# A change to a kernel

A Trainium2 kernel in raw Bass. Each change is traced through the code before it is run; then its result is given, and at the end why.

## The inputs

From the reference program:

~~~python
kernel_name = 'mk_flamingo_gated_d4_seqx_r8_60f9cd'
~~~

The reference program's inputs, by name, type and shape:

~~~text
x: float32 [16, 128, 256]
ctx_1024: float32 [16, 128, 128]
fside_BxSx2_0: float32 [16, 128, 2]
mask_BxS2_bf1: bool [16, 128]
g_xattn: float32 [4]
g_ffn: float32 [4]
L0_xattn_Wq: float32 [256, 256]
L0_xattn_Wkv: float32 [128, 512]
L0_xattn_Wout: float32 [256, 256]
L0_xattn_bout: float32 [256]
L0_ffn_w1: float32 [704, 256]
L0_ffn_w2: float32 [256, 704]
L0_ffn_w3: float32 [704, 256]
L1_xattn_Wq: float32 [256, 2048]
L1_xattn_Wk: float32 [128, 1024]
L1_xattn_Wv: float32 [128, 1024]
L1_xattn_Wo: float32 [2048, 256]
L1_ffn_ln1_w: float32 [256]
L1_ffn_ln2_w: float32 [256]
L1_ffn_Wq: float32 [256, 256]
L1_ffn_Wk: float32 [256, 256]
L1_ffn_Wv: float32 [256, 256]
L1_ffn_Wo: float32 [256, 256]
L1_ffn_A: float32 [256, 16]
L1_ffn_B: float32 [16, 1024]
L1_ffn_W_in_base: float32 [1024, 256]
L1_ffn_W_up_base: float32 [1024, 256]
L1_ffn_W_down: float32 [256, 1024]
L2_xattn_Wq: float32 [256, 2048]
L2_xattn_Wk: float32 [128, 2048]
L2_xattn_Wv: float32 [128, 2048]
L2_xattn_Wo: float32 [2048, 256]
L2_xattn_gq: float32 [128]
L2_xattn_gk: float32 [128]
L2_ffn_w_gate: float32 [1024, 256]
L2_ffn_w_up: float32 [1024, 256]
L2_ffn_w_down: float32 [256, 1024]
L3_xattn_Wq: float32 [256, 256]
L3_xattn_bq: float32 [256]
L3_xattn_Wk: float32 [128, 256]
L3_xattn_bk: float32 [256]
L3_xattn_Wv: float32 [128, 256]
L3_xattn_bv: float32 [256]
L3_xattn_Wkv_dca: float32 [128, 512]
L3_xattn_bkv_dca: float32 [512]
L3_xattn_qn_w: float32 [16]
L3_xattn_qn_b: float32 [16]
L3_xattn_kn_w: float32 [16]
L3_xattn_kn_b: float32 [16]
L3_xattn_kn_dca_w: float32 [16]
L3_xattn_kn_dca_b: float32 [16]
L3_xattn_Wo: float32 [256, 256]
L3_xattn_bo: float32 [256]
L3_ffn_router_w: float32 [256, 8]
L3_ffn_w1: float32 [8, 256, 1024]
L3_ffn_w2: float32 [8, 512, 256]
L3_ffn_w_gate: float32 [256, 1024]
L3_ffn_w_up: float32 [256, 1024]
L3_ffn_w_down: float32 [1024, 256]
~~~

## The kernel

This version passes the check below. Parts that the changes do not touch are left out, as marked.

~~~python
from contextlib import ExitStack
import numpy as np
import concourse.bass as bass
from concourse import mybir
ALU = mybir.AluOpType
ACT = mybir.ActivationFunctionType
F32 = mybir.dt.float32
BF16 = mybir.dt.bfloat16
F32R = mybir.dt.float32r
U8 = mybir.dt.uint8
AX = mybir.AxisListType.X
BATCH, TOK, DIM, CDIM = 16, 128, 256, 128
P = 128
KD = DIM // P
GROUP = 4
TURNS = BATCH // GROUP
# ... lines 17 to 43 left out
class Count:
    def __init__(self, sem):
        self.sem, self.base, self.per, self.turns = sem, 1, 0, 0
    def begin(self, per, turns=TURNS):
        self.base += self.per * self.turns
        self.per, self.turns = per, turns
    def at(self, i, n):
        return i * self.per + (self.base + n)
def build(nc, stop, x_in, ctxT_in, pos_in, mrow_in, mcol_in, gates_in, weights, wo_in, experts_in, out):
    with ExitStack() as ctx:
        def sb(name, shape, dt=F32):
            return ctx.enter_context(nc.sbuf_tensor(name, shape, dt))
        def count(name):
            return Count(ctx.enter_context(nc.semaphore(name)))
        X = sb("X", [P, BATCH, DIM])
        XNT = sb("XNT", [P, KD, BATCH * TOK])
        WREG = [sb(f"WREG{r}", [P, max(WIDTH[r::2])]) for r in range(2)]
        TG = sb("TG", [P, 8])
        SINCOS = sb("SINCOS", [P, 2, BATCH, 4])
        MCOL = sb("MCOL", [P, BATCH])
        IDENT = sb("IDENT", [P, P])
# ... lines 65 to 71 left out
        STAT = sb("STAT", [P, 256])
        PS = [ctx.enter_context(nc.psum_tensor(f"PS{b}", [P, 512], F32)) for b in range(8)]
        PSB = [b[:, :].bitcast(BF16) for b in PS]
        w_loaded = [count(f"w_loaded{s}") for s in range(len(LAYOUT))]
        inputs_loaded = count("inputs_loaded")
        stored = count("stored")
        dve_step, act_step, pool_step = count("dve_step"), count("act_step"), count("pool_step")
        rstd_in, rstd_out = count("rstd_in"), count("rstd_out")
        xn_ready, xnT_ps, xnT_sb = count("xn_ready"), count("xnT_ps"), count("xnT_sb")
        copied = count("copied")
        ctx_loaded = count("ctx_loaded")
        qk_ps, v_ps, qk_pad, qkT_ps, qkT_sb, v_sb = (count(n) for n in ("qk_ps", "v_ps", "qk_pad", "qkT_ps", "qkT_sb", "v_sb"))
        s_ps, s_sub, p_exp, p_norm, pT_ps, pT_sb, av_ps = (count(n) for n in ("s_ps", "s_sub", "p_exp", "p_norm", "pT_ps", "pT_sb", "av_ps"))
# ... lines 85 to 91 stand in the diff
        wo_loaded = [count("wo_loaded0"), count("wo_loaded1")]
        x_hi, x_lo, w_hi, w_lo = (count(n) for n in ("x_hi", "x_lo", "w_hi", "w_lo"))
        raw_loaded = [count("raw_loaded0"), count("raw_loaded1")]
        q_ps, qT_sb = count("q_ps"), count("qT_sb")
# ... lines 96 to 100 left out
        def apart(eng):
            eng.memset(STAT[:, 255:256], 0.0)
# ... lines 103 to 110 left out
            def link(self, ins):
                self.step(ins)
                self.settle()
# ... lines 114 to 129 left out
        def begin(turns, **per):
            for name, n in per.items():
                named[name].begin(n, turns)
        named = dict(dve_step=dve_step, act_step=act_step, pool_step=pool_step, rstd_in=rstd_in, rstd_out=rstd_out,
                     xn_ready=xn_ready, xnT_ps=xnT_ps, xnT_sb=xnT_sb, copied=copied, qk_ps=qk_ps, v_ps=v_ps,
# ... lines 135 to 141 stand in the diff
            begin(1, dve_step=STEPS, act_step=STEPS, pool_step=STEPS, p_exp=1, s_sub=1)
            T1, QP = tile("angles", [P, 256]), tile("raw", [P, 1024])
            ang = T1[:, 0:128].rearrange("p (c b f) -> p c b f", c=2, b=BATCH)
            turn = T1[:, 128:256].rearrange("p (c b f) -> p c b f", c=2, b=BATCH)
            pos = QP[:, 0:BATCH * 2].rearrange("p (b a) -> p b a", a=2)
            mcol8 = tile("mcol8", [P, BATCH], U8)[:, :]
            with nc.Block() as block:
                @block.sync
                def _(sp):
# ... lines 151 to 153 left out
                    sp.dma_start(X[:, :, :], x_in).then_inc(inputs_loaded.sem, 16)
# ... lines 155 to 194 left out
                def _(act):
                    act.wait_ge(s_sub.sem, s_sub.at(0, 1))
                    nc.scalar.activation(SINCOS[:, :, :, :], ang, ACT.Sin).then_inc(act_step.sem, 1)
                    nc.scalar.activation(TG[:, :], QP[:, 512:520], ACT.Tanh).then_inc(p_exp.sem, 1)
                    act.wait_ge(p_exp.sem, p_exp.at(0, 1))
                    act.sem_inc(act_step.sem, STEPS - 1)
        def norm_block(prefetch, kind="plain", tg=None):
            begin(TURNS, dve_step=STEPS, rstd_in=1 + (kind == "rms"), rstd_out=1 + (kind == "rms"), xn_ready=1,
                  xnT_ps=KD, xnT_sb=KD)
            XN, SQ = tile("xn", [P, GROUP, DIM]), tile("sq", [P, GROUP, DIM])
# ... lines 205 to 209 left out
            with nc.Block() as block:
# ... lines 211 to 215 left out
                def _(dve):
                    with dve.Fori(0, TURNS) as i:
# ... lines 218 to 225 left out
                        dve.tensor_scalar(var, mv[:, :, 1], 1e-5, None, ALU.add).then_inc(rstd_in.sem, 1)
# ... lines 227 to 235 left out
                        if kind == "rms":
                            ch.settle()
                            for b in range(GROUP):
                                ch.step(dve.tensor_tensor_reduce(SQ[:, b, :], XN[:, b, :], XN[:, b, :], 1.0, 0.0,
                                                                 ALU.mult, ALU.add, aux[:, b:b + 1]))
                                xb = X[:, bass.ds(i * GROUP + b, 1), :].rearrange("p a d -> p (a d)")
# ... lines 242 to 244 left out
                            dve.tensor_scalar(var, aux, 1.0 / DIM, 1e-6, ALU.mult, ALU.add).then_inc(rstd_in.sem, 1)
# ... lines 246 to 263 left out
                def _(pool):
                    with pool.Fori(0, TURNS) as i:
                        for n in range(1 + (kind == "rms")):
                            pool.wait_ge(rstd_in.sem, rstd_in.at(i, n + 1))
# ... lines 268 to 278 left out
                def _(act):
                    dst = XQT if kind == "quant" else XNT
                    with act.Fori(0, TURNS) as i:
                        for k in range(KD):
                            act.wait_ge(xnT_ps.sem, xnT_ps.at(i, k + 1))
                            act.copy(dst[:, k, bass.ds(i * GT, GT)], PS[k][:, :]).then_inc(xnT_sb.sem, 1)
        def small_attention(s, tg, NH, HD, kind, prefetch=None, MODT=None):
            seg, causal = kind == "dca", kind == "causal"
            SL = 4 * HD
            PER = P // SL
            NS = NH // 4
# ... lines 290 to 293 left out
            OFF = dict(project=-9, heads=-8, turn=-4, value=-1, score=0, pad_max=NS - 1, turn_max=NS,
                       score_t=NS + 1, av=NS + 3, attended=2 * NS + 3, turn_out=2 * NS + 4, out=2 * NS + 5,
                       add=2 * NS + 6, mod=2 * NS + 7)
            LASTP = BATCH - 1 + OFF["mod"] // NS
            FIRSTP = OFF["project"] // NS
            LOOP0 = 3
            LOOPS = (BATCH + FIRSTP - LOOP0) // 3
            S_BANK = (0, 0) if seg else (0, 1)
            begin(BATCH, copied=1, ctx_loaded=0 if causal else 16 * len(segs), qk_ps=1, v_ps=1, qk_pad=1, qkT_ps=4,
                  qkT_sb=4, v_sb=1, s_ps=NS, s_max=NS, m_pad=1, mT_ps=2, mT_sb=2, st_ps=NS, p_exp=NS, av_ps=NS,
# ... lines 304 to 310 stand in the diff
                qp, kp = tile("qp", [P, 3, NH, SL], F32R), tile("kp", [P, 3, NH, SL], F32R)
                qT, kT, qM = (tile(n, [P, 3, 8, TOK], F32R) for n in ("qT", "kT", "qM"))
                vs = tile("vs", [P, 3, NH, V])
                pT = tile("pT", [P, 2, 512])
                prod = None if causal else tile("prod", [P, 4, NH * HD // 2])
# ... lines 316 to 322 left out
                aT = tile("aT", [P, KD, TOK]) if causal else None
                vbias = tile("vbias", [P, DIM]) if seg else None
                obias = None if causal else tile("obias", [P, DIM])
                wq, wo = wk(s, "wq", KD), wk(s, "wo", KD)
                def slot_ops(beta, u):
                    for stage, count_ in STAGES:
                        for n in range(count_):
# ... lines 330 to 337 stand in the diff
                        if start_of_period:
                            start_of_period(beta)
                        for u in range(NS):
                            for stage, back, n in slot_ops(beta, u):
                                if stage not in stages:
                                    continue
                                if isinstance(beta, int) and not 0 <= beta - back < BATCH:
                                    continue
                                stages[stage](beta - back, n, (phase - back) % 3)
# ... lines 347 to 356 left out
                def _(sp):
                    if prefetch is not None:
                        load_weights(sp, prefetch)
                    if not causal:
                        sp.wait_ge(pool_step.sem, pool_step.at(0, 1))
                        def load(b, r, again):
# ... lines 363 to 366 left out
                            for a, (lo, hi) in enumerate(segs):
                                sp.dma_start(cs[:, r, a, lo:hi], ctxT_in[:, bass.ds(b, 1), lo:hi].rearrange("p b t -> p (b t)"))\
# ... lines 369 to 373 left out
                                load(i * 3 + r, r, True)
                        load(BATCH - 1, 0, True)
                @block.gpsimd
# ... lines 377 to 384 stand in the diff
                        pool.tensor_scalar(obias[:, :], w(s, "bo"), TG[:, tg:tg + 1], None, ALU.mult).then_inc(gained.sem, 1)
                        pool.wait_ge(gained.sem, gained.at(0, 2))
                    def copy(b, r, again):
                        if again:
                            pool.wait_ge(v_ps.sem, v_ps.at(b - 3, 1))
                        if not causal:
                            xb = X[:, bass.ds(b, 1), :].rearrange("p a d -> p (a d)")
                            pool.tensor_tensor(xb, xb, obias[:, :], ALU.add)
                        src = XNT[:, :, bass.ds(b * TOK, TOK)]
                        pool.tensor_copy(xs[:, r, :, :], src).then_inc(copied.sem, 1)
                    def head_rstd(b):
                        for n in range(2):
                            pool.wait_ge(rstd_in.sem, rstd_in.at(b, n + 1))
# ... lines 398 to 414 left out
                def _(pe):
                    pe.wait_ge(w_loaded[s].sem, 32)
                    if causal:
                        pe.wait_ge(gained.sem, gained.at(0, 1))
# ... lines 419 to 428 left out
                    def project(b, n, r):
# ... lines 430 to 432 left out
                        if not (isinstance(b, int) and b == 0):
                            pe.wait_ge(qk_pad.sem, qk_pad.at(b - 1, 1))
# ... lines 435 to 438 left out
                    def value(b, n, r):
                        before = OFF["add"] // NS + 1
                        if not (isinstance(b, int) and b < before):
                            pe.wait_ge(x_done.sem, x_done.at(b - before, 1))
                            if causal:
                                pe.wait_ge(qT_sb.sem, qT_sb.at(b - before, 1))
                        if not (isinstance(b, int) and b == 0):
                            pe.wait_ge(v_sb.sem, v_sb.at(b - 1, 1))
# ... lines 447 to 453 left out
                    def turn(b, n, r):
                        if n == 0:
                            pe.wait_ge(qk_pad.sem, qk_pad.at(b, 1))
                        if NS == 4 and n < 2:
                            if not (isinstance(b, int) and b < 2):
                                pe.wait_ge(mT_sb.sem, mT_sb.at(b - 2, n + 1))
                            elif n:
                                pe.wait_ge(qkT_sb.sem, qkT_sb.at(b, n))
                        elif n == 0:
                            if not (isinstance(b, int) and b < 2):
                                pe.wait_ge(mT_sb.sem, mT_sb.at(b - 2, 2))
# ... lines 465 to 473 left out
                    def turn_max(b, n, r):
                        if n == 0:
                            pe.wait_ge(m_pad.sem, m_pad.at(b, 1))
# ... lines 477 to 481 left out
                        else:
                            pe.wait_ge(mT_sb.sem, mT_sb.at(b, 1))
# ... lines 484 to 487 left out
                        ins.then_inc(mT_ps.sem, 1)
                    def score(b, u, r):
# ... lines 490 to 493 left out
                        if u >= d:
                            pe.wait_ge(s_max.sem, s_max.at(b, u - d + 1))
                        elif not (isinstance(b, int) and b == 0):
                            pe.wait_ge(s_max.sem, s_max.at(b - 1, NS + u - d + 1))
# ... lines 498 to 507 left out
                    def score_t(b, u, r):
                        j, half = u % PER, u // PER
                        pe.wait_ge(mT_sb.sem, mT_sb.at(b, half + 1))
                        if u >= 2:
                            pe.wait_ge(p_exp.sem, p_exp.at(b, u - 1))
                        elif not (isinstance(b, int) and b == 0):
                            pe.wait_ge(p_exp.sem, p_exp.at(b - 1, NS + u - 1))
# ... lines 515 to 524 left out
                    def av(b, u, r):
                        j, half = u % PER, u // PER
                        pe.wait_ge(p_exp.sem, p_exp.at(b, u + 1))
                        if u == 0:
                            pe.wait_ge(v_sb.sem, v_sb.at(b, 1))
# ... lines 530 to 539 left out
                    def turn_out(b, n, r):
                        pe.wait_ge(o_tok.sem, o_tok.at(b, 1))
                        ahead = OFF["turn_out"] // NS
                        if not isinstance(b, int) or b + ahead < BATCH:
                            pe.wait_ge(v_sb.sem, v_sb.at(b + ahead, 1))
                        elif b + ahead == BATCH:
                            pe.wait_ge(v_sb.sem, v_sb.at(BATCH - 1, 1))
                        if not (isinstance(b, int) and b == 0):
                            pe.wait_ge(x_done.sem, x_done.at(b - 1, 1))
# ... lines 549 to 553 left out
                    def out_(b, n, r):
# ... lines 555 to 564 left out
                        ins.then_inc(out_ps.sem, 1)
                    def mod(b, n, r):
                        pe.wait_ge(x_done.sem, x_done.at(b, 1))
                        a = wk(s, "a", KD)
                        for c in range(KD):
                            ins = pe.matmul(PS[7][0:16, 0:TOK], a[:, c, :], aT[:, c, :], start=(c == 0), stop=(c == KD - 1))
                        ins.then_inc(q_ps.sem, 1)
                    run(pe, dict(score=score, score_t=score_t, av=av, turn=turn, turn_max=turn_max, turn_out=turn_out,
# ... lines 573 to 578 stand in the diff
                        for r in range(3):
                            dve.tensor_copy(kp[:, r, :, MR:MR + NM], w(s, "segc").unsqueeze(1).broadcast_to([P, NH, NM]))
                        for r in range(3):
                            for a in range(2):
                                ins = dve.tensor_copy(vs[:, r, :, a * (HD + 1) + HD],
                                                      w(s, "segc")[:, 2 * a:2 * a + 1].broadcast_to([P, NH]))
                        ins = dve.tensor_tensor(vbias[:, :], w(s, "bv"), w(s, "bvd"), ALU.add)
                        ins.then_inc(gained.sem, 1)
                    else:
                        for r in range(3):
                            ins = dve.tensor_copy(kp[:, r, :, MR:MR + NM], ONES[:, 0:NM].unsqueeze(1).broadcast_to([P, NH, NM]))
                        if not causal:
                            ins.then_inc(gained.sem, 1)
                    if causal:
# ... lines 593 to 600 left out
                        ins.then_inc(gained.sem, 1)
                    dve.wait_ge(gained.sem, gained.at(0, 1 if causal else 2))
# ... lines 603 to 613 left out
                    def heads(b, n, r):
# ... lines 615 to 637 left out
                        else:
                            if n < 2:
# ... lines 640 to 649 left out
                                dve.tensor_scalar(hvar[:, n, :], mean, 1.0 / HD, 1e-6, ALU.mult, ALU.add).then_inc(rstd_in.sem, 1)
# ... lines 651 to 660 left out
                        if n == 2:
                            if not (isinstance(b, int) and b < 3):
                                dve.wait_ge(mT_ps.sem, mT_ps.at(b - 3, 2))
# ... lines 664 to 666 left out
                            dve.sem_inc(qk_pad.sem, 1)
                    def score(b, u, r):
# ... lines 669 to 678 left out
                        ins.then_inc(s_max.sem, 1)
                    def pad_max(b, n, r):
                        ch = chain[0]
                        ch.settle()
                        dve.wait_ge(s_max.sem, s_max.at(b, NS))
# ... lines 684 to 691 left out
                        dve.sem_inc(m_pad.sem, 1)
                    def attended(b, n, r):
                        ch = chain[0]
                        dve.wait_ge(av_ps.sem, av_ps.at(b, NS))
                        if not (isinstance(b, int) and b == 0):
                            dve.wait_ge(oT_ps.sem, oT_ps.at(b - 1, 1))
                        if seg:
# ... lines 699 to 711 left out
                            dve.tensor_tensor(otok[:, 0, :], otok[:, 0, :], vbias[:, :], ALU.add).then_inc(o_tok.sem, 1)
# ... lines 713 to 717 left out
                    def add(b, n, r):
                        dve.wait_ge(out_ps.sem, out_ps.at(b, 1))
                        src = PS[7][:, DIM:2 * DIM]
                        if causal:
                            if not (isinstance(b, int) and b == 0):
                                dve.wait_ge(q_ps.sem, q_ps.at(b - 1, 1))
                            dve.tensor_copy(aT[:, :, :].rearrange("p c t -> p (c t)"), src).then_inc(x_done.sem, 1)
                            return
                        xb = X[:, bass.ds(b, 1), :].rearrange("p a d -> p (a d)")
                        dve.scalar_tensor_tensor(out=xb, in0=src, scalar=TG[:, tg:tg + 1], in1=xb,
                                                 op0=ALU.mult, op1=ALU.add).then_inc(x_done.sem, 1)
# ... lines 729 to 734 left out
                def _(act):
                    act.wait_ge(pool_step.sem, pool_step.at(0, 1))
                    def turn(b, n, r):
                        act.wait_ge(qkT_ps.sem, qkT_ps.at(b, n + 1))
                        dst = (qT, kT)[n // 2][:, r, 4 * (n % 2):4 * (n % 2) + 4, :].rearrange("p n t -> p (n t)")
                        act.copy(dst, PS[5][:, :]).then_inc(qkT_sb.sem, 1)
                    def turn_max(b, n, r):
                        act.wait_ge(mT_ps.sem, mT_ps.at(b, n + 1))
                        act.copy(qM[:, r, 4 * n:4 * n + 4, :].rearrange("p n t -> p (n t)"), PS[5][:, :]).then_inc(mT_sb.sem, 1)
                    def value(b, n, r):
                        act.wait_ge(v_ps.sem, v_ps.at(b, 1))
                        if not (isinstance(b, int) and b < 3):
                            act.wait_ge(av_ps.sem, av_ps.at(b - 3, NS))
# ... lines 748 to 753 left out
                        act.copy(dst, src).then_inc(v_sb.sem, 1)
                    def score_t(b, u, r):
# ... lines 756 to 758 left out
                        elif not (isinstance(b, int) and b == 0):
                            act.wait_ge(av_ps.sem, av_ps.at(b - 1, NS + u - 1))
                        act.activation(pT[:, u % 2, :], PS[2 + u % 2][:, :], ACT.Exp, scale=float(HD) ** -0.5).then_inc(p_exp.sem, 1)
                    def turn_out(b, n, r):
                        act.wait_ge(oT_ps.sem, oT_ps.at(b, 1))
                        if not (isinstance(b, int) and b == 0):
                            act.wait_ge(out_ps.sem, out_ps.at(b - 1, 1))
                        act.copy(oT[:, :, :], PS[7][:, 0:DIM].rearrange("p (c t) -> p c t", c=KD)).then_inc(oT_sb.sem, 1)
                    def mod(b, n, r):
                        act.wait_ge(q_ps.sem, q_ps.at(b, 1))
                        act.activation(MODT[:, bass.ds(b * TOK, TOK)], PS[7][0:16, 0:TOK], ACT.Tanh).then_inc(qT_sb.sem, 1)
                    run(act, dict(score_t=score_t, turn=turn, turn_max=turn_max, value=value, turn_out=turn_out, mod=mod))
        def big_attention(s, tg, kind, prefetch=None):
            rms = kind == "rms"
            W = 2 if rms else GROUP
            turns = BATCH // W
            WT = W * TOK
            N = 4 * W
            NKV = N if rms else 16
            NR = 2 * N if rms else 0
            lag = 2 if rms else 1
            END = N + lag + 6
            begin(turns, dve_step=STEPS, act_step=STEPS, copied=1, ctx_loaded=16, v_ps=NKV, v_sb=NKV,
                  q_ps=NR if rms else N, sq_done=NR, rstd_in=NR, rstd_out=NR, qk_pad=NR, qkT_ps=NR,
                  qT_sb=NR if rms else N, s_ps=N, s_sub=N, p_exp=N, p_norm=N, pT_ps=N, pT_sb=N, av_ps=N, oT_sb=N,
                  out_ps=N, x_done=W)
# ... lines 785 to 790 left out
            QT, KT, VS = tile("QT", [P, 4096]), tile("KT", [P, 4096]), tile("VS", [P, 4096])
            QP, KP = tile("QP", [P, 1024]), tile("KP", [P, 1024])
            PR, PTS = tile("PR", [P, 2, 512]), tile("PTS", [P, 2, 512])
            QN, SQ, QTS, OTS = (QT[:, n * 1024:(n + 1) * 1024].rearrange("p (a n) -> p a n", a=2) for n in range(4))
            kT = KT[:, :].rearrange("p (b h t) -> p b h t", b=W, t=TOK) if rms else KT[:, :].rearrange("p (h b t) -> p b h t", b=W, t=TOK)
            vs = VS[:, :].rearrange("p (b n) -> p b n", b=W)
            nmax = STAT[:, 0:8].rearrange("p (a h) -> p a h", a=2)
# ... lines 798 to 809 stand in the diff
                def _(sp):
                    sp.dma_start(WO[:, :], wo_in[int(rms)]).then_inc(wo_loaded[int(rms)].sem, 16)
                    if not rms:
                        sp.dma_start(mraw, mrow_in).then_inc(mask_loaded.sem, 16)
                    if prefetch is not None:
                        load_weights(sp, prefetch)
                    with sp.Fori(0, turns) as i:
                        sp.wait_ge(v_ps.sem, v_ps.at(i, 0))
                        sp.dma_start(CS[:, 0, 0:WT].rearrange("p (b t) -> p b t", t=TOK),
                                     ctxT_in[:, bass.ds(i * W, W), :]).then_inc(ctx_loaded.sem, 16)
                @block.gpsimd
                def _(pool):
                    if not rms:
                        pool.wait_ge(gained.sem, gained.at(0, 1))
                    with pool.Fori(0, turns) as i:
# ... lines 825 to 829 left out
                        pool.tensor_copy(XS[:, :, 0:WT], XNT[:, :, bass.ds(i * WT, WT)]).then_inc(copied.sem, 1)
                        for m in range(NR):
                            pool.wait_ge(rstd_in.sem, rstd_in.at(i, m + 1))
# ... lines 833 to 835 left out
                def _(pe):
                    pe.wait_ge(w_loaded[s].sem, 32)
                    pe.wait_ge(wo_loaded[int(rms)].sem, 16)
                    def keys_values(i, n):
                        if n >= 4:
                            pe.wait_ge(v_sb.sem, v_sb.at(i, n - 3))
                        if n < 8:
                            ins = pe.matmul(PS[n % 4][:, :], w(s, "wk")[:, n * P:(n + 1) * P], CS[:, 0, :], start=True, stop=True)
                        else:
                            b, half = divmod(n - 8, 2)
# ... lines 846 to 848 left out
                    def values_of(i, n):
                        b, part = divmod(n, 4)
                        if n >= 4:
                            pe.wait_ge(v_sb.sem, v_sb.at(i, n - 3))
                        pe.matmul(PS[n % 4][:, :], CS[:, 0, b * TOK:(b + 1) * TOK], w(s, "wv")[:, part * 512:(part + 1) * 512],
                                  start=True, stop=True).then_inc(v_ps.sem, 1)
# ... lines 855 to 863 stand in the diff
                        else:
                            for c in range(KD):
                                ins = pe.matmul(bank[:, :], XS[:, c, tok], wq[:, c, cols], start=(c == 0), stop=(c == KD - 1))
                        ins.then_inc(q_ps.sem, 1)
                    def turn_item(i, m):
                        pe.wait_ge(qk_pad.sem, qk_pad.at(i, m + 1))
                        back = 1 if m > N else 2
                        if m >= back:
                            pe.wait_ge(qT_sb.sem, qT_sb.at(i, m - back + 1))
# ... lines 873 to 885 left out
                    def scores(i, t):
                        b, part = divmod(t, 4)
                        pe.wait_ge(qT_sb.sem, qT_sb.at(i, NR - N + t + 1 if rms else t + 1))
                        if t == 0:
                            pe.wait_ge(v_sb.sem, v_sb.at(i, NKV))
                        if t >= 2:
                            pe.wait_ge(s_sub.sem, s_sub.at(i, t - 1))
                        if not rms:
# ... lines 894 to 897 left out
                        for c in range(4):
                            h = 4 * part + c
                            ins = pe.matmul(PS[t % 2][:, c * P:(c + 1) * P], QTS[:, t % 2, c * P:(c + 1) * P],
                                            kT[:, b, h if rms else h // 2, :], start=rms, stop=True, skip_group_check=True)
# ... lines 902 to 911 stand in the diff
                        pe.wait_ge(pT_sb.sem, pT_sb.at(i, t + 1))
                        if t:
                            pe.wait_ge(oT_sb.sem, oT_sb.at(i, t))
                        n = 4 if rms else 2
                        for c in range(n):
                            cols = slice(c * 512 // n, (c + 1) * 512 // n)
                            g = n * part + c
                            ins = pe.matmul(PS[4][:, cols], vs[:, b, g * P:(g + 1) * P], PTS[:, t % 2, cols], start=True, stop=True)
                        ins.then_inc(av_ps.sem, 1)
                    def project_out(i, t):
                        b, part = divmod(t, 4)
                        pe.wait_ge(oT_sb.sem, oT_sb.at(i, t + 1))
                        if part == 0:
                            pe.wait_ge(x_done.sem, x_done.at(i, b))
# ... lines 926 to 928 left out
                        ins.then_inc(out_ps.sem, 1)
                    with pe.Fori(0, turns) as i:
                        pe.wait_ge(copied.sem, copied.at(i, 1))
                        pe.wait_ge(ctx_loaded.sem, ctx_loaded.at(i, 16))
                        pe.wait_ge(x_done.sem, x_done.at(i, 0))
# ... lines 934 to 945 left out
                        for t in range(END):
# ... lines 947 to 957 left out
                            if 0 <= t - lag - 2 < N:
                                turn_probs(i, t - lag - 2)
                            if 0 <= t - lag - 3 < N:
                                values(i, t - lag - 3)
                            if 0 <= t - lag - 4 < N:
                                project_out(i, t - lag - 4)
                @block.vector
                def _(dve):
                    if not rms:
                        dve.wait_ge(mask_loaded.sem, 16)
# ... lines 968 to 975 stand in the diff
                            dve.wait_ge(qkT_ps.sem, qkT_ps.at(i, m - 1))
                        src = PS[item_bank(m)][:, :].rearrange("p (h c) -> p h c", h=4)
                        dve.tensor_tensor(QN[:, m % 2, :].rearrange("p (h c) -> p h c", h=4), src,
                                          qrstd[:, m % 2, :].unsqueeze(2).broadcast_to([P, 4, P]), ALU.mult).then_inc(qk_pad.sem, 1)
                    def subtract_max(ch, i, t):
                        S = PS[t % 2][:, :].rearrange("p (h c) -> p h c", h=4)
                        dve.wait_ge(s_ps.sem, s_ps.at(i, t + 1))
                        ch.link(dve.tensor_reduce(nmax[:, t % 2, :], S, AX, ALU.max, negate=True))
                        if t >= 2:
                            dve.wait_ge(pT_ps.sem, pT_ps.at(i, t - 1))
                        dve.tensor_tensor(PR[:, t % 2, :].rearrange("p (h c) -> p h c", h=4), S,
                                          nmax[:, t % 2, :].unsqueeze(2).broadcast_to([P, 4, P]), ALU.add).then_inc(s_sub.sem, 1)
                    def normalise(ch, i, t):
                        pr = PR[:, t % 2, :].rearrange("p (h c) -> p h c", h=4)
                        psum_ = psums[:, t % 2, :]
                        dve.wait_ge(p_exp.sem, p_exp.at(i, t + 1))
                        ch.link(dve.tensor_reduce(psum_, pr, AX, ALU.add))
                        ch.link(dve.reciprocal(psum_, psum_))
                        dve.tensor_tensor(pr, pr, psum_.unsqueeze(2).broadcast_to([P, 4, P]), ALU.mult).then_inc(p_norm.sem, 1)
# ... lines 995 to 1004 stand in the diff
                                subtract_max(ch, i, t - lag)
                            if rms and t < N:
# ... lines 1007 to 1018 stand in the diff
                    if rms:
                        act.wait_ge(w_loaded[s].sem, 32)
                    def square_item(i, m):
                        act.wait_ge(q_ps.sem, q_ps.at(i, m + 1))
                        if m >= 2:
                            act.wait_ge(rstd_in.sem, rstd_in.at(i, m - 1))
                        act.activation(SQ[:, m % 2, :], PS[item_bank(m)][:, :], ACT.Square).then_inc(sq_done.sem, 1)
# ... lines 1026 to 1037 left out
                    def keys_values_out(i, n):
                        act.wait_ge(v_ps.sem, v_ps.at(i, n + 1))
                        if rms:
                            b, part = divmod(n, 4)
                            act.copy(vs[:, b, part * 512:(part + 1) * 512], PS[n % 4][:, :]).then_inc(v_sb.sem, 1)
                        elif n < 8:
                            act.copy(kT[:, :, n, :], PS[n % 4][:, :].rearrange("p (b t) -> p b t", b=W)).then_inc(v_sb.sem, 1)
                        else:
                            b, half = divmod(n - 8, 2)
                            act.activation(vs[:, b, half * 512:(half + 1) * 512], PS[n % 4][:, :], ACT.Copy,
                                           scale=mcol[:, b:b + 1]).then_inc(v_sb.sem, 1)
                    def queries_out(i, t):
# ... lines 1050 to 1052 left out
                        act.copy(QTS[:, t % 2, :], PS[6 + t % 2][:, :]).then_inc(qT_sb.sem, 1)
                    def exponent(i, t):
                        act.wait_ge(s_sub.sem, s_sub.at(i, t + 1))
                        act.activation(PR[:, t % 2, :], PR[:, t % 2, :], ACT.Exp, scale=float(P) ** -0.5).then_inc(p_exp.sem, 1)
                    def probs_out(i, t):
# ... lines 1058 to 1064 stand in the diff
                            act.wait_ge(out_ps.sem, out_ps.at(i, t - 1))
                        act.copy(OTS[:, t % 2, :], PS[4][:, :]).then_inc(oT_sb.sem, 1)
                    with act.Fori(0, turns) as i:
                        if rms:
# ... lines 1069 to 1091 left out
        def ffn_block(s, kind, pairs, tg=None, MODT=None):
            mod, moe = kind == "mod", kind == "moe"
# ... lines 1094 to 1097 left out
            begin(1, w_hi=4 * pairs, w_lo=4 * pairs, x_hi=1 + T * pairs, x_lo=1 + T * pairs, q_ps=TURNS * mod,
                  qk_pad=mod, raw_loaded0=16 * (pairs - 1), raw_loaded1=16 * (pairs - 1))
# ... lines 1100 to 1133 left out
            with nc.Block() as block:
# ... lines 1135 to 1143 left out
                def _(pe):
                    if mod:
# ... lines 1146 to 1150 left out
                        pe.wait_ge(qk_pad.sem, qk_pad.at(0, 1))
# ... lines 1152 to 1168 left out
                    def project_down(q, n):
# ... lines 1170 to 1172 left out
                        if f == 0:
                            pe.wait_ge(x_done.sem, x_done.at(q, max(t - 1, 0)))
# ... lines 1175 to 1181 left out
                        ins.then_inc(down_ps.sem, 1)
# ... lines 1183 to 1194 left out
                def _(act):
                    act.wait_ge(w_loaded[s].sem, 32)
                    def w_high(a, j):
                        cols = slice(j * HALF, (j + 1) * HALF)
                        act.copy(WHI[:, a, cols], raw[a][:, cols]).then_inc(w_hi.sem, 1)
                    def x_high(t):
                        g = t % TURNS
                        act.copy(XHI[:, t % 2, :, :], XNT[:, :, g * GT:(g + 1) * GT]).then_inc(x_hi.sem, 1)
# ... lines 1203 to 1239 left out
                def _(dve):
# ... lines 1241 to 1255 left out
                    def combine(ch, q, t):
# ... lines 1257 to 1259 left out
                        for b in range(GROUP):
                            xb = X[:, g * GROUP + b, :]
# ... lines 1262 to 1283 left out
        def quant_block(s, tg, prefetch=None):
# ... lines 1285 to 1303 left out
            with nc.Block() as block:
# ... lines 1305 to 1369 left out
                def _(dve):
# ... lines 1371 to 1413 left out
                    def add_out(i, b):
                        dve.wait_ge(down_ps.sem, down_ps.at(i, b + 1))
                        xb = X[:, bass.ds(i * GROUP + b, 1), :].rearrange("p a d -> p (a d)")
# ... lines 1417 to 1429 left out
        def router_block(s, tg, prefetch=None):
# ... lines 1431 to 1442 left out
            with nc.Block() as block:
# ... lines 1444 to 1448 left out
                def _(pool):
                    with pool.Fori(0, TURNS) as i:
                        pool.wait_ge(s_ps.sem, s_ps.at(i, 0))
                        pool.tensor_copy(XS[:, :, :], XNT[:, :, bass.ds(i * GT, GT)]).then_inc(copied.sem, 1)
# ... lines 1453 to 1499 left out
        def last_block():
            with nc.Block() as block:
                @block.sync
                def _(sp):
                    sp.dma_start(out, X[:, :, :]).then_inc(stored.sem, 16)
# ... lines 1505 to 1555 left out
def lay_out(i):
# ... lines 1557 to 1570 left out
    return [
# ... lines 1572 to 1579 left out
        units(c("L2_ffn_w_gate").T, c("L2_ffn_w_up").T, c("L2_ffn_w_down").T),
        [rows(c("L3_xattn_Wq")), l3k, l3v, kvd[:, :DIM], kvd[:, DIM:], rows(c("L3_xattn_Wo")),
         everywhere(c("L3_xattn_bq")), rows_of(everywhere(b3k), everywhere(c("L3_xattn_bkv_dca")[:DIM])), everywhere(b3v),
         everywhere(c("L3_xattn_bkv_dca")[DIM:]), everywhere(c("L3_xattn_bo")), heads("qn_w"), heads("qn_b"), rows_of(heads("kn_w"), heads("kn_dca_w")),
# ... lines 1584 to 1590 stand in the diff
    nc = bacc.Bacc("TRN2", target_bir_lowering=False, num_devices=1)
    mask = np.asarray(inputs["mask_BxS2_bf1"]).view(np.uint8)
    arrays = {
        "x": np.asarray(inputs["x"]).transpose(1, 0, 2),
# ... lines 1595 to 1614 left out
~~~

## The check

Each version is built for the chip and then run in the instruction-level simulator with its race detector on. The run must end, and the outputs must be finite and agree with the reference within bounds. A version can fail by a data race, a semaphore race, a deadlock, NaN or inf, wrong values, a read of memory that it has not written, or a refusal by the build. The simulator fills memory that was never written with NaN and refuses most reads of bytes that still belong to an earlier tile. The race detector takes semaphore waits and drains, with what follows from them, as order. Queue order serves between TensorE's matmuls and transposes, except in the row-tile case below; on another engine it does not order a compute instruction's write after an earlier compute instruction's read, whatever the distance. It also counts as data races, when nothing orders them, two engines on one PSUM bank and 32-partition quadrant, reads included; two matmuls from different row tiles of one tiling mode into one bank and quadrant; and two Pool instructions in which different Q7 cores both read or both write the same 16 partitions, the cores being counted from each operand's start partition. A wait on an engine's compute instruction covers its earlier compute instructions. Most reads of SBUF or PSUM bytes last written under another tensor's name are refused, padding included.

## Change 1, to the kernel above

~~~diff
--- before.py
+++ after.py
@@ -85,7 +85,7 @@
         o_tok, oT_ps, oT_sb, out_ps, x_done = (count(n) for n in ("o_tok", "oT_ps", "oT_sb", "out_ps", "x_done"))
         gu_ps, silu_done, h_done, down_ps = (count(n) for n in ("gu_ps", "silu_done", "h_done", "down_ps"))
         sq_done = count("sq_done")
-        gained = count("gained")
+        gained, zeroed = count("gained"), count("zeroed")
         s_max, m_pad, mT_ps, mT_sb, st_ps = (count(n) for n in ("s_max", "m_pad", "mT_ps", "mT_sb", "st_ps"))
         mask_loaded = count("mask_loaded")
         quant_step = count("quant_step")
@@ -135,7 +135,7 @@
                      qk_pad=qk_pad, qkT_ps=qkT_ps, qkT_sb=qkT_sb, v_sb=v_sb, s_ps=s_ps, s_sub=s_sub, p_exp=p_exp,
                      p_norm=p_norm, pT_ps=pT_ps, pT_sb=pT_sb, av_ps=av_ps, o_tok=o_tok, oT_ps=oT_ps, oT_sb=oT_sb,
                      out_ps=out_ps, x_done=x_done, gu_ps=gu_ps, silu_done=silu_done, h_done=h_done,
-                     down_ps=down_ps, sq_done=sq_done, gained=gained, s_max=s_max, m_pad=m_pad, mT_ps=mT_ps, mT_sb=mT_sb,
+                     down_ps=down_ps, sq_done=sq_done, gained=gained, zeroed=zeroed, s_max=s_max, m_pad=m_pad, mT_ps=mT_ps, mT_sb=mT_sb,
                      st_ps=st_ps, ctx_loaded=ctx_loaded, q_ps=q_ps, qT_sb=qT_sb,
                      x_hi=x_hi, x_lo=x_lo, w_hi=w_hi, w_lo=w_lo, raw_loaded0=raw_loaded[0], raw_loaded1=raw_loaded[1])
         def first_block():
@@ -304,7 +304,7 @@
                   o_tok=1, oT_ps=1, oT_sb=1, out_ps=1, x_done=1, rstd_in=2 * seg, rstd_out=2 * seg,
                   q_ps=int(causal), qT_sb=int(causal))
             begin(LASTP - FIRSTP + 1, dve_step=STEPS)
-            begin(1, pool_step=1, gained=1 if causal else 2)
+            begin(1, pool_step=1, zeroed=1, gained=1 if causal else 2)
             with nc.Block() as block:
                 xs = tile("xs", [P, 3, KD, TOK])
                 cs = None if causal else tile("cs", [P, 3, len(segs), TOK])
@@ -330,8 +330,8 @@
                             back, at = divmod(OFF[stage] + n, NS)
                             if at == u:
                                 yield stage, back, n
-                STAGES = [("score", NS), ("score_t", NS), ("av", NS), ("pad_max", 1), ("turn_max", 2), ("turn", 4),
-                          ("attended", 1), ("turn_out", 1), ("out", 1), ("add", 1), ("mod", int(causal)),
+                STAGES = [("attended", 1), ("add", 1), ("score", NS), ("score_t", NS), ("av", NS), ("pad_max", 1),
+                          ("turn_max", 2), ("turn", 4), ("turn_out", 1), ("out", 1), ("mod", int(causal)),
                           ("value", 1), ("project", 1), ("heads", 3)]
                 def run(eng, stages, start_of_period=None, end_of_period=None):
                     def period(beta, phase):
@@ -377,8 +377,6 @@
                 def _(pool):
                     if not causal:
                         pool.memset(cs[:, :, :, :], 0.0)
-                    pool.memset(qp[:, :, :, :].bitcast(F32), 0.0)
-                    pool.memset(kp[:, :, :, :].bitcast(F32), 0.0)
                     pool.memset(vs[:, :, :, :], 1.0).then_inc(pool_step.sem, 1)
                     if not causal:
                         pool.wait_ge(w_loaded[s].sem, 32)
@@ -573,6 +571,9 @@
                                  out=out_, mod=mod, value=value, project=project))
                 @block.vector
                 def _(dve):
+                    dve.memset(qp[:, :, :, :].bitcast(F32), 0.0)
+                    dve.memset(kp[:, :, :, :].bitcast(F32), 0.0).then_inc(zeroed.sem, 1)
+                    dve.wait_ge(zeroed.sem, zeroed.at(0, 1))
                     dve.wait_ge(pool_step.sem, pool_step.at(0, 1))
                     if seg:
                         dve.wait_ge(w_loaded[s].sem, 32)
@@ -798,12 +799,13 @@
             psums = STAT[:, 16:24].rearrange("p (a h) -> p a h", a=2)
             qvar = STAT[:, 32:40].rearrange("p (a h) -> p a h", a=2)
             qrstd = STAT[:, 48:56].rearrange("p (a h) -> p a h", a=2)
-            qsum = STAT[:, 64:68]
+            qsum = STAT[:, 64:72].rearrange("p (a h) -> p a h", a=2)
             mcol = STAT[:, 240:240 + GROUP]
             mraw = QP[0:1, 0:512].bitcast(U8)
             mrow = KP[0:1, :].bitcast(BF16)
             mgroup = QP[0:1, 512:768].bitcast(BF16)
-            item_bank = lambda m: 6 if m >= N else (6, 4)[m % 2]
+            item_bank = lambda m: (6, 3)[m % 2] if m >= N else (6, 4)[m % 2]
+            probs_bank = lambda t: 2 if rms else 2 + t % 2
             itemT_bank = lambda m: 7 if m >= N else (7, 5)[m % 2]
             with nc.Block() as block:
                 @block.sync
@@ -855,9 +857,10 @@
                     def item(i, m):
                         b, part = divmod(m % N, 4)
                         tok, cols = slice(b * TOK, (b + 1) * TOK), slice(part * 512, (part + 1) * 512)
-                        back = 1 if m > N else 2
-                        if m >= back:
-                            pe.wait_ge(qk_pad.sem, qk_pad.at(i, m - back + 1))
+                        if m >= 2:
+                            pe.wait_ge(qk_pad.sem, qk_pad.at(i, m - 1))
+                        if m == N + 1:
+                            pe.wait_ge(v_sb.sem, v_sb.at(i, NKV))
                         bank = PS[item_bank(m)]
                         if m < N:
                             ins = pe.matmul(bank[:, :], CS[:, 0, tok], w(s, "wk")[:, cols], start=True, stop=True)
@@ -902,10 +905,11 @@
                         ins.then_inc(s_ps.sem, 1)
                     def turn_probs(i, t):
                         pe.wait_ge(p_norm.sem, p_norm.at(i, t + 1))
-                        if t >= 2:
-                            pe.wait_ge(pT_sb.sem, pT_sb.at(i, t - 1))
+                        d = 1 if rms else 2
+                        if t >= d:
+                            pe.wait_ge(pT_sb.sem, pT_sb.at(i, t - d + 1))
                         for c in range(4):
-                            ins = pe.transpose(PS[2 + t % 2][:, c * P:(c + 1) * P], PR[:, t % 2, c * P:(c + 1) * P], IDENT[:, :])
+                            ins = pe.transpose(PS[probs_bank(t)][:, c * P:(c + 1) * P], PR[:, t % 2, c * P:(c + 1) * P], IDENT[:, :])
                         ins.then_inc(pT_ps.sem, 1)
                     def values(i, t):
                         b, part = divmod(t, 4)
@@ -968,8 +972,8 @@
                         dve.tensor_scalar(mrow, mraw, 1.0, BIG, ALU.subtract, ALU.mult).then_inc(gained.sem, 1)
                     def norm_item(ch, i, m):
                         dve.wait_ge(sq_done.sem, sq_done.at(i, m + 1))
-                        ch.link(dve.tensor_reduce(qsum, SQ[:, m % 2, :].rearrange("p (h c) -> p h c", h=4), AX, ALU.add))
-                        dve.tensor_scalar(qvar[:, m % 2, :], qsum, 1.0 / P, 1e-5, ALU.mult, ALU.add).then_inc(rstd_in.sem, 1)
+                        ch.link(dve.tensor_reduce(qsum[:, m % 2, :], SQ[:, m % 2, :].rearrange("p (h c) -> p h c", h=4), AX, ALU.add))
+                        dve.tensor_scalar(qvar[:, m % 2, :], qsum[:, m % 2, :], 1.0 / P, 1e-5, ALU.mult, ALU.add).then_inc(rstd_in.sem, 1)
                     def scale_item(ch, i, m):
                         dve.wait_ge(rstd_out.sem, rstd_out.at(i, m + 1))
                         if m >= 2:
@@ -995,10 +999,18 @@
                     with dve.Fori(0, turns) as i:
                         ch = Chain(dve, dve_step, i)
                         if rms:
+                            norm_item(ch, i, 0)
                             for m in range(N):
-                                norm_item(ch, i, m)
+                                if m + 1 < N:
+                                    norm_item(ch, i, m + 1)
                                 scale_item(ch, i, m)
                         for t in range(END):
+                            b, late = divmod(t - lag - 5 - 3, 4)
+                            if late == 0 and 0 <= b < W:
+                                dve.wait_ge(out_ps.sem, out_ps.at(i, 4 * b + 4))
+                                xb = X[:, bass.ds(i * W + b, 1), :].rearrange("p a d -> p (a d)")
+                                dve.scalar_tensor_tensor(out=xb, in0=PS[5][:, 0:DIM], scalar=TG[:, tg:tg + 1], in1=xb,
+                                                         op0=ALU.mult, op1=ALU.add).then_inc(x_done.sem, 1)
                             if rms and t < N:
                                 norm_item(ch, i, N + t)
                             if 0 <= t - lag < N:
@@ -1007,12 +1019,6 @@
                                 scale_item(ch, i, N + t)
                             if 0 <= t - lag - 1 < N:
                                 normalise(ch, i, t - lag - 1)
-                            b, late = divmod(t - lag - 5 - 3, 4)
-                            if late == 0 and 0 <= b < W:
-                                dve.wait_ge(out_ps.sem, out_ps.at(i, 4 * b + 4))
-                                xb = X[:, bass.ds(i * W + b, 1), :].rearrange("p a d -> p (a d)")
-                                dve.scalar_tensor_tensor(out=xb, in0=PS[5][:, 0:DIM], scalar=TG[:, tg:tg + 1], in1=xb,
-                                                         op0=ALU.mult, op1=ALU.add).then_inc(x_done.sem, 1)
                         ch.close()
                 @block.scalar
                 def _(act):
@@ -1058,7 +1064,7 @@
                         act.wait_ge(pT_ps.sem, pT_ps.at(i, t + 1))
                         if t >= 2:
                             act.wait_ge(av_ps.sem, av_ps.at(i, t - 1))
-                        act.copy(PTS[:, t % 2, :], PS[2 + t % 2][:, :]).then_inc(pT_sb.sem, 1)
+                        act.copy(PTS[:, t % 2, :], PS[probs_bank(t)][:, :]).then_inc(pT_sb.sem, 1)
                     def attended(i, t):
                         act.wait_ge(av_ps.sem, av_ps.at(i, t + 1))
                         if t >= 2:
@@ -1584,7 +1590,7 @@
          rows_of(heads("kn_b"), heads("kn_dca_b")), segc],
         [rows(c("L3_ffn_router_w")), *units(c("L3_ffn_w_gate"), c("L3_ffn_w_up"), c("L3_ffn_w_down"))],
     ]
-STOP = 99
+STOP = 22
 def kernel(**inputs):
     import concourse.bacc as bacc
     from concourse.bass_utils import run_bass_kernel_spmd
~~~

### Trace

1. The hunks, in order.
 - A new counter `zeroed`, added also to `named`.
 - `small_attention`: `begin(1, ..., zeroed=1, ...)`.
 - `STAGES`: "attended" and "add" move to the front of each slot.
 - The memsets of `qp` and `kp` move from Pool to Vector, with an inc and a wait on `zeroed`.
 - `big_attention`: `qsum` becomes STAT 64:72, two halves. `item_bank` for m >= N alternates banks 6 and 3. `probs_bank` is 2 for rms.
 - `item` waits on `qk_pad` two items back, plus `v_sb` at m == N + 1.
 - `turn_probs` and `probs_out` use `probs_bank`, with distance d.
 - `norm_item` uses the half of `qsum` for its m, and runs one item ahead in the key phase.
 - The residual add moves to the top of the t loop.
 - `STOP` 99 becomes 22.

2. `zeroed` values. `Count` starts at base 1, and at(0,1) is 2 in the first call. Waits such as `x_done.at(i, 0)` at i = 0 need the full base, which starts at 1, so some unprinted line raises each counter by one; the new one is entered in `named`, which `begin` also uses. In a second call base is 2 and the target 3, against 2 + 1 increments. The seeding line is not printed; membership in `named` is the visible condition.

3. Does anyone use `qp` or `kp` before the Vector memset ends? The inc sits on the second memset, and a wait on it covers the first. Vector waits for it before its pad copies into `kp` and before `heads`. TensorE `turn` waits `qk_pad`, raised by Vector after that. ScalarE's printed stages write `qT`, `kT`, `qM`, `vs`, `pT`, `oT` and `MODT`, not `qp`. Pool keeps `vs` and `cs`, and `pool_step` still follows both. A Vector memset of fp32 SBUF is legal. The removed Pool lines carried no wait or increment.

4. Stage order on Vector: now attended, add, score, pad_max, heads. Can attended block a score that its own input needs? Take NS = 2: attended(b) is at slot 7, the last av(b) at slot 6, and turn_out(b-1) at slot 8 - 2 = 6. With NS = 4 these are 11, 10 and 8. TensorE in those slots waits on Vector work of earlier slots: score(u) asks for `s_max` of u - d, score_t for `p_exp` and `mT_sb`. Add(b) is at 10, out(b) at 9, and mod(b-1) at 9. turn_out(b+1) at slot 10 asks for x_done(b), now issued sooner. value(b) at 2b - 1 asks for x_done(b - 6), slot 2b - 2. No loop closes.

5. What did the old order cover that it no longer covers? An `x_done` or `o_tok` wait no longer includes score and pad_max of that slot. Their consumers name their own counters: `s_max` in score, `m_pad` in turn_max. pad_max opens with `ch.settle()` and waits `s_max`. Its maxima are rewritten by score(b+1,0); the settling inside lines 684 to 691 is not printed, but `dve.sem_inc(m_pad.sem, 1)` is a separate increment that must already follow completed writes. Bank 7 is still gated: turn_out(b) waits x_done(b-1). `aT` is gated by `q_ps`.

6. rms banks. N = 8, so items 8, 9, 10, 15 use 6, 3, 6, 3. Item 8 waits at(i,7), so item 6 on bank 6 is scaled. Item 9 waits item 7; item 10 waits item 8. Each scale follows `rstd_out`, hence the Square read, so both readers are done before a rewrite.

7. Does bank 3 collide with the values phase? values_of n = 3 and 7 use it and ScalarE reads it. Item 9 waits `v_sb.at(i, NKV)`, all eight copies; items 11, 13, 15 follow on the queue. At the next trip values_of n = 3 has no `v_sb` wait, but TensorE first waits `x_done.at(i, 0)`. That is the add at t = 14 of the previous trip, long after scale(15) at t = 7. The wait covers earlier Vector instructions, and scale(15) follows Square(15). Probabilities no longer use bank 3 in rms.

8. Bank 2 alone for probabilities. turn_probs(t) waits `pT_sb.at(i, t)`, the copy of t - 1. At t = 0 there is no wait, but scores(0) already waited all `v_sb`, so bank 2 is free. Could this deadlock? values(t-1) waits for the same copy in the same trip, directly afterwards. A loop would need exponent(t+2) queued before probs_out(t-1): it hangs on subtract_max(t+2), which waits `pT_ps.at(i, t+1)`, i.e. turn_probs(t). subtract_max(t+2) falls at trip t + 4, while copy t - 1 is feasible at trip t + 3. ScalarE's trip order (lines 1069 to 1091) is not printed. For the other kind, d = 2 and bank 2 + t % 2 repeat the old code.

9. Norm running ahead. Vector does norm 0, norm 1, scale 0, norm 2, scale 1, ... norm 7, scale 6, scale 7. norm(m+1) needs Square(m+1), which needs item(m+1), which waits scale(m-1): already issued. Square(m+1) also needs norm(m-1). `qvar[(m+1)%2]` was last read by Pool for m - 1, and scale(m-1) waited that `rstd_out`. This needs TensorE and ScalarE to reach item and Square m + 1 without first passing the transpose of m; those loops (934 to 945, 1069 to 1091) are left out. The key items' alternating banks 6 and 4 fit such lookahead but do not prove it.

10. `qsum`. The reduce of m writes half m % 2, last read by the tensor_scalar of m - 2. The `ch.link` in m - 1 comes after that read and its wait covers it; item 8 after 6 has item 7's link between. Within one item the link orders reduce before read. Columns 64 to 72 meet none of 48:56, 240:244 or 255.

11. The moved add. For rms it is at t = 10 and 14. It waits project_out(3), TensorE trip 9, whose turn_probs(5) needs normalise(5) of Vector trip 8. project_out(4) at trip 10 then asks for x_done(1), now earlier. For the other kind, t = 9 and project_out(3) is at trip 8. The last adds (14 and 21) still follow every subtract and normalise, which end by 10 and 17. Chain steps keep their number.

12. `STOP = 22`. Its use in lines 1505 to 1555 is not printed. The printed material shows four layers with attention and feed-forward; norm plus body for each gives 16 blocks, and first, last and a router make about 19. By that count 22 cuts nothing, though a finer count could differ.

13. Weighing. No printed line yields a failure. The riskiest new access is the item write to bank 3, closed by the `v_sb.at(i, NKV)` wait and by `x_done.at(i, 0)` at the next trip. What remains is unprinted: the TensorE and ScalarE orders behind steps 8 and 9, with a hang as their failure, and the meaning of 22. The forecast is that the version passes.

Verdict before the run: it passes the check (chance of passing: 71 in 100).

### Result

The version passed the check.

## Why change 1 passed

A near version failed with a data race:

~~~text
RaceCondition: Single-core race (core 0)
WRITE(STAT) without proper synchronization with prior op READ(STAT) which is DVE instruction #1882, but this WRITE is only synchronized with DVE instructions through #1881.
Prior Instruction I-10983 : DVE TensorScalarPtr wait:S[dve_step]>=R[DVE_tmp_10980] out=[dt.float32@STAT_set+32:[[256, 128], [1, 4]]] in=[dt.float32@STAT_set+64:[[256, 128], [1, 4]], 0.0078125, 0.00001] op0=AluOpType.mult reverse0=False op1=AluOpType.add reverse1=False apply_transpose=False is_tensor_scalar_addr=False is_scalar_tensor_tensor=False is_tensor_tensor_scan=False negate_second_output=False  update:S[rstd_in]++1
[cut]
~~~

From that version to this one:

~~~diff
--- before.py
+++ after.py
@@ -800,5 +800,5 @@
             qvar = STAT[:, 32:40].rearrange("p (a h) -> p a h", a=2)
             qrstd = STAT[:, 48:56].rearrange("p (a h) -> p a h", a=2)
-            qsum = STAT[:, 64:68]
+            qsum = STAT[:, 64:72].rearrange("p (a h) -> p a h", a=2)
             mcol = STAT[:, 240:240 + GROUP]
             mraw = QP[0:1, 0:512].bitcast(U8)
@@ -973,6 +973,6 @@
                     def norm_item(ch, i, m):
                         dve.wait_ge(sq_done.sem, sq_done.at(i, m + 1))
-                        ch.link(dve.tensor_reduce(qsum, SQ[:, m % 2, :].rearrange("p (h c) -> p h c", h=4), AX, ALU.add))
-                        dve.tensor_scalar(qvar[:, m % 2, :], qsum, 1.0 / P, 1e-5, ALU.mult, ALU.add).then_inc(rstd_in.sem, 1)
+                        ch.link(dve.tensor_reduce(qsum[:, m % 2, :], SQ[:, m % 2, :].rearrange("p (h c) -> p h c", h=4), AX, ALU.add))
+                        dve.tensor_scalar(qvar[:, m % 2, :], qsum[:, m % 2, :], 1.0 / P, 1e-5, ALU.mult, ALU.add).then_inc(rstd_in.sem, 1)
                     def scale_item(ch, i, m):
                         dve.wait_ge(rstd_out.sem, rstd_out.at(i, m + 1))
~~~

The easiest place to break is `qsum` once the key loop issues `norm_item(ch, i, m + 1)` before `scale_item(ch, i, m)`. In the kernel before the change `qsum` was one set of four columns. There norm m + 1 came after scale m, whose `rstd_out` wait follows Pool's wait on `rstd_in`, so the `tensor_scalar` of m had finished reading.

With norm ahead, at most scale m - 1 stands between (nothing for m = 0), and it covers the read of m - 1, not m. The near version kept one `qsum`. Its message names a Vector read of STAT+64, four columns, writing STAT+32 (even m), as #1882, with the later write ordered only through #1881. The writer is not named; likely it is the next item's `tensor_reduce`, and #1881 is likely the linked reduce.

`qsum[:, m % 2, :]` makes the reduce of m overwrite what item m - 2 read. The `ch.link` of item m - 1 lies between; its wait covers that read.

The deciding rule is the check's, and the message applies it: off TensorE, queue order does not order a compute instruction's write after an earlier compute instruction's read. The Vector page warns that the DRAIN does not make a same-engine read-after-write safe; for this write-after-read it states nothing. The near version on a chip: not run.

The trace in hindsight. The forecast was right. Step 10 decided it: the write of half m % 2 meets the read of m - 2, and "`ch.link` in m - 1 comes after that read". Recounted, this holds for items 2 to 15, items 8 after 6 included. The step did not say that a single `qsum` would race under the new order, which the near run shows.

One phrase above is false: step 4 lists `p_exp` and `mT_sb` under Vector work, but ScalarE's `score_t` and `turn_max` raise them; its conclusion stands, since the values waited for come from earlier slots. Steps 2, 4, 5, 8 and 9 leaned on left-out lines: the seeding of counters, `d` in score, the inside of pad_max, and the TensorE and ScalarE loop orders. Step 12 was a guess from a block count. The pass settles, for the simulator, that step 9's running ahead does not hang and that step 12's limit cuts nothing the check needs.

To carry over. When a Vector stage is moved one item ahead of the stage whose semaphore wait used to separate items, list each scratch buffer it rewrites and find the wait that covers the previous item's read; a buffer with one copy may have lost it.
